# A change to a kernel

A Trainium2 kernel in raw Bass. Each change is traced through the code before it is run; then its result is given, and at the end why.

## The inputs

From the reference program:

~~~python
kernel_name = 'mk_gnn_preln_d4_gnn_r32_7e2ba3'
~~~

The reference program's inputs, by name, type and shape:

~~~text
x: float32 [3125, 128]
src: int32 [100000]
dst: int32 [100000]
edge_attr_16: float32 [100000, 16]
L0_gnn_Wl: float32 [128, 128]
L0_gnn_bl: float32 [128]
L0_gnn_Wr: float32 [128, 128]
L0_gnn_br: float32 [128]
L1_gnn_W: float32 [128, 128]
L1_gnn_a: float32 [4, 80]
L2_gnn_Ws: float32 [5, 128, 128]
L2_gnn_bs: float32 [5, 128]
L3_gnn_W: float32 [128, 128]
L3_gnn_b: float32 [128]
~~~

## The kernel

This version passes the check below. Parts that the changes do not touch are left out, as marked.

~~~python
import concourse.bass as bass
from concourse import mybir
from concourse.alu_op_type import AluOpType as ALU
from contextlib import ExitStack
import numpy as np
F32 = mybir.dt.float32
F16 = mybir.dt.float16
BF16 = mybir.dt.bfloat16
I32 = mybir.dt.int32
I16 = mybir.dt.int16
ACT = mybir.ActivationFunctionType
AX = mybir.AxisListType
P = 128
NODES = 3125
EDGES = 100000
D = 128
TILES = -(-NODES // P)
PAD_NODES = P * TILES
STEPS = -(-EDGES // P)
PAD_EDGES = P * STEPS
HEADS, HEAD_D, EDGE_F = 4, 32, 16
ROUNDS = 5
RING = 2
K = 17
CHUNKS = STEPS // K
LOOPS = CHUNKS // RING
assert K * CHUNKS == STEPS and LOOPS * RING == CHUNKS
KP = 3
KG = K - KP
PARTS = 3
HOT_TILES = 5
HOT_GROUPS = TILES // HOT_TILES
# ... lines 33 to 36 left out
ZERO_ROW = PAD_EDGES
SPARE = PAD_EDGES + 1
SCAN_ROWS = SPARE + P
WIDE = D + HEADS
PAYLOAD = 2 + HEADS
GROUP = 4
STEP_GROUPS = [(a, min(GROUP, K - a)) for a in range(0, K, GROUP)]
NSG = len(STEP_GROUPS)
TILE_GROUPS = [(a, min(GROUP, TILES - a)) for a in range(0, TILES, GROUP)]
NTG = len(TILE_GROUPS)
P_SAGE, P_ATT, P_MAX, P_GCN_S, P_GCN_D = 0, 1, 2, 2 + ROUNDS, 3 + ROUNDS
J_L, J_R, J_WH, J_CONV, J_GCN = 0, 1, 2, 3, 3 + ROUNDS
class Steps:
# ... lines 50 to 61 left out
    def enter(self, turn, per):
        self.outer.append((self.n, self.at, per))
        self.at, self.n = turn * per + self.value(), 0
# ... lines 65 to 68 left out
def build(nc, x, src, dst, edge_attr, Wl, Wr, W1, W2T, W3T, bl, br, b2, b3, att, out):
    es = ExitStack()
    with es:
        def sb(name, shape, dt=F32):
            return es.enter_context(nc.sbuf_tensor(name, shape, dt))
        def sem(name):
            return es.enter_context(nc.semaphore(name))
        table = nc.dram_tensor("table", (PAD_NODES, D), F32).ap()
        wide_table = nc.dram_tensor("wide_table", (PAD_NODES, WIDE), F32).ap()
        src_term_table = nc.dram_tensor("src_term_table", (PAD_NODES, HEADS), F32).ap()
        end_table = [nc.dram_tensor(f"end_table_{o}", (PAD_NODES, 1), F32).ap() for o in "sd"]
        payload_sorted = nc.dram_tensor("payload_sorted", (PAD_EDGES, PAYLOAD), F32).ap()
        src_term_at_start = nc.dram_tensor("src_term_at_start", (PAD_EDGES + PAD_NODES, HEADS), F32).ap()
        fetched_ids = [nc.dram_tensor(f"fetched_ids_{o}", (FETCHED, P), I16).ap() for o in "sd"]
        running = [nc.dram_tensor(f"running_{o}", (SCAN_ROWS, D), F32).ap() for o in "sd"]
        running_pk = [r[0:PAD_EDGES, :].rearrange("(p s) d -> p (s d)", s=STEPS) for r in running]
        X = sb("X", [P, TILES, D])
# ... lines 86 to 92 stand in the diff
        key = sb("key", [P, STEPS])
        dst_f = sb("dst_f", [P, STEPS])
        cont = [sb("cont_s", [P, STEPS]), sb("cont_d", [P, STEPS])]
        limit = sb("limit", [P, STEPS])
        sorted_sb = sb("sorted_sb", [P, STEPS, PAYLOAD])
        terms = sb("terms", [P, STEPS, HEADS])
        dst_hi, dst_lo = (terms[:].rearrange("p s h -> p (s h)")[:, h * STEPS:(h + 1) * STEPS] for h in range(2))
        def carver(tile):
            at = [0]
            def take(shape, dt=F32):
                words = -(-int(np.prod(shape)) * mybir.dt.size(dt) // 4)
                view = tile[:, at[0]:at[0] + words].bitcast(dt)[:, 0:int(np.prod(shape))]
                at[0] += words
                names = "abcd"[:len(shape)]
                return view.rearrange(f"p ({' '.join(names)}) -> p {' '.join(names)}",
                                      **dict(zip(names, shape))) if len(shape) > 1 else view
# ... lines 109 to 117 left out
        hi_hot_T = [take([GROUP, P], F16) for s in range(RING)]
        same_hi = [take([GROUP, P], F16) for s in range(RING)]
        attr = [take([K, EDGE_F]) for s in range(RING)]
        payload = [take([K, PAYLOAD]) for s in range(RING)]
# ... lines 122 to 132 stand in the diff
        node_id = sb("node_id", [P, TILES])
        gathered = [sb(f"gathered{s}", [P, K, WIDE]) for s in range(RING)]
        scanned = [sb(f"scanned{s}", [P, K, D]) for s in range(RING)]
        index_ring = [sb(f"index_ring{s}", [P, K], I32) for s in range(RING)]
        hi_hot = [scanned[s][:].rearrange("p k d -> p (k d)").bitcast(F16)[:, 0:K * P]
                  .rearrange("p (k n) -> p k n", k=K) for s in range(RING)]
        in_r = R[:].rearrange("p t d -> p (t d)").bitcast(F16)
# ... lines 140 to 155 left out
        attr_products = gathered[1][:].rearrange("p k w -> p (k w)")[:, 0:K * HEADS * EDGE_F]\
            .rearrange("p (k h f) -> p k h f", k=K, h=HEADS)
        degree = [sb("degree_s", [P, TILES]), sb("degree_d", [P, TILES])]
# ... lines 159 to 164 left out
        spare_row = sb("spare_row", [P, TILES])
# ... lines 166 to 171 left out
        fix_row = [sb("fix_row_s", [P, 1], I32), sb("fix_row_d", [P, 1], I32)]
# ... lines 173 to 181 left out
        logit = sb("logit", [P, K, HEADS])
        top = sb("top", [P, K])
        stat = sb("stat", [P, TILES])
        stat2 = sb("stat2", [P, TILES])
        dst_term = sb("dst_term", [P, TILES, HEADS])
        src_term = sb("src_term", [P, TILES, HEADS])
        first_terms = sb("first_terms", [P, HEADS])
        w_l, w_r, w_1, w_3 = (sb(n, [P, D]) for n in ("w_l", "w_r", "w_1", "w_3"))
        w_2 = sb("w_2", [P, ROUNDS, D])
        bias_l, bias_r, bias_3 = (sb(n, [P, D]) for n in ("bias_l", "bias_r", "bias_3"))
        bias_2 = sb("bias_2", [P, ROUNDS, D])
        att_w = sb("att_w", [P, HEADS, 2 * HEAD_D + EDGE_F])
        bank = [es.enter_context(nc.psum_tensor(f"bank{b}", [P, 512], F32)) for b in range(8)]
        delta_ps = bank[0][:, 0:TILES * (K + 1)].rearrange("p (t k) -> p t k", k=K + 1)
# ... lines 196 to 202 stand in the diff
        state_T_ps = bank[4][:, 0:P]
        joined_ps = bank[4][:, 0:P]
        unbroken_ps = bank[4][:, 0:P]
        id_rows_ps = bank[4][:, 0:P]
        fetched_ps = [[bank[b + j] for j in range(KP)] for b in (5, 1)]
# ... lines 208 to 211 left out
        vec = sem("vec")
# ... lines 213 to 217 left out
        counted = sem("counted")
# ... lines 219 to 251 left out
        state_ready = sem("state_ready")
# ... lines 253 to 255 left out
        fix_read = sem("fix_read")
        fix_made = sem("fix_made")
        fix_written = sem("fix_written")
        nodes_read = [sem(f"nodes_read{g}") for g in range(NTG)]
# ... lines 260 to 263 left out
        product_read = sem("product_read")
# ... lines 265 to 267 left out
        table_ready = sem("table_ready")
# ... lines 269 to 279 left out
        parts_ready = sem("parts_ready")
        ids_loaded = [sem(f"ids_loaded{s}") for s in range(RING)]
        node_hot_made = sem("node_hot_made")
# ... lines 283 to 286 left out
        elu_exp = sem("elu_exp")
# ... lines 288 to 296 left out
        def _(sp):
# ... lines 298 to 303 left out
            sp.dma_start(X[:], by_node(x)).then_inc(x_loaded, 16)
# ... lines 305 to 332 left out
            def store_ends(order):
                sp.wait_ge(ends_made, order + 1)
                with nc.allow_non_contiguous_dma(reason="a word of each node"):
                    sp.dma_start(by_node(end_table[order]), end[order][:].unsqueeze(2)).then_inc(ends_stored, 16)
            store_ends(0)
            def store_table(groups_before, rows):
                for g, (a, m) in enumerate(TILE_GROUPS):
                    sp.wait_ge(table_ready, groups_before + g + 1)
                    sp.dma_start(by_node(table)[:, a:a + m, :], rows[:, a:a + m, :]).then_inc(table_stored, 16)
# ... lines 342 to 357 left out
            with nc.allow_non_contiguous_dma(reason="four words of each node"):
                sp.dma_start(by_node(src_term_table), src_term[:]).then_inc(src_terms_stored, 16)
                sp.dma_start(by_node(wide_table)[:, :, 0:D], U[:]).then_inc(wide_stored, 16)
                sp.dma_start(by_node(wide_table)[:, :, D:WIDE], dst_term[:]).then_inc(wide_stored, 16)
            sp.wait_ge(src_terms_scattered, 16 * TILES)
            sp.dma_start(terms[:].rearrange("p s h -> p (s h)"),
                         src_term_at_start[0:PAD_EDGES, :].rearrange("(p s) h -> p (s h)", s=STEPS))\
                .then_inc(src_terms_loaded, 16)
            store_running(P_ATT, 0)
            store_table(NTG, U)
            with sp.Fori(0, ROUNDS - 1) as r:
                store_running(r + P_MAX, 1)
                store_table((r + 2) * NTG, U)
            store_running(P_MAX + ROUNDS - 1, 1)
            store_table((ROUNDS + 1) * NTG, H)
            store_running(P_GCN_S, 0)
            store_running(P_GCN_D, 1)
            sp.wait_ge(out_ready, 1)
            sp.dma_start(by_node(out), X[:]).then_inc(out_stored, 16)
            sp.wait_ge(out_stored, 16)
            sp.wait_ge(zeros_stored, 16 * 5)
            sp.wait_ge(table_stored, 16 * NTG * (ROUNDS + 2))
        @block.gpsimd
        def _(pool):
            pool.iota(iota_i[:], pattern=[[1, P]], base=0, channel_multiplier=0).then_inc(iota_made, 1)
            pool.iota(row_i[:], pattern=[[0, 1]], base=0, channel_multiplier=1).then_inc(iota_made, 1)
            def gather(out_, table_, index, done):
                pool.indirect_dma_start(out=out_, out_offset=None, in_=table_,
                                        in_offset=bass.IndirectOffsetOnAxis(ap=index, axis=0)).then_inc(done, 16)
            def scatter(table_, index, rows, done):
                pool.indirect_dma_start(out=table_, out_offset=bass.IndirectOffsetOnAxis(ap=index, axis=0),
                                        in_=rows, in_offset=None).then_inc(done, 16)
# ... lines 390 to 396 left out
            def read_first_ends(order):
                pool.wait_ge(ends_stored, 16 * (order + 1))
                pool.wait_ge(key0_made, order + 1)
                gather(end_of_first[order][:], end_table[order], key0_i[order][:], first_ends_read)
            def gather_edges(pass_no, order, table_, width):
                with pool.Fori(0, LOOPS) as i:
                    for s in range(RING):
                        n = i * RING + s + pass_no * CHUNKS
                        pool.wait_ge(rows_free, n + 1)
                        pool.tensor_copy(index_ring[s][:], ids[order][:, chunk(i * RING + s)]).then_inc(index_copied, 1)
                        pool.wait_ge(index_copied, n + 1)
                        pool.sem_inc(gathering, 1)
                        for k in range(KG):
                            gather(gathered[s][:, k, 0:width], table_, index_ring[s][:, k:k + 1], rows_gathered[s])
            def read_nodes(pass_no, order):
                pool.wait_ge(scan_slot_free, (pass_no + 1) * CHUNKS + RING)
                pool.sem_inc(gathering, 1)
                gather(fix_rows[:], running[order], fix_row[order][:], fix_read)
                pool.wait_ge(fix_made, pass_no + 1)
                pool.sem_inc(gathering, 1)
                scatter(running[order], fix_row[order][:], fix_rows[:], fix_written)
                pool.wait_ge(fix_written, (pass_no + 1) * 16)
                pool.sem_inc(gathering, 1)
                for g, (a, m) in enumerate(TILE_GROUPS):
# ... lines 421 to 429 stand in the diff
            for t in range(TILES):
                scatter(src_term_at_start, start_row[:, t:t + 1], src_term[:, t, :], src_terms_scattered)
            pool.wait_ge(src_terms_stored, 16)
# ... lines 433 to 435 left out
            gather_edges(P_ATT, 0, wide_table, WIDE)
            read_nodes(P_ATT, 0)
            pool.wait_ge(table_stored, 16 * NTG * 2)
            with pool.Fori(0, ROUNDS - 1) as r:
                gather_edges(r + P_MAX, 1, table, D)
                read_nodes(r + P_MAX, 1)
                pool.wait_ge(table_stored, r * (16 * NTG) + 16 * NTG * 3)
            gather_edges(P_MAX + ROUNDS - 1, 1, table, D)
            read_nodes(P_MAX + ROUNDS - 1, 1)
            pool.wait_ge(table_stored, 16 * NTG * (ROUNDS + 2))
            gather_edges(P_GCN_S, 0, table, D)
            read_nodes(P_GCN_S, 0)
            gather_edges(P_GCN_D, 1, table, D)
            read_nodes(P_GCN_D, 1)
        @block.tensor
        def _(pe):
            def count_begin(order):
                nc.tensor.matmul(count_ps[order], zeros_b[:], zeros_b[:, 0:TILES], start=True, stop=False)
            def count_chunk(order, m, s, his, los):
                pe.wait_ge(count_hot_made, m + 1 + order * CHUNKS)
                for k in range(K):
                    last = nc.tensor.matmul(count_ps[order], his[s][:, k, :], los[s][:, k, :], start=False, stop=False)
                last.then_inc(count_hot_used, 1)
            def count_end(order):
                nc.tensor.matmul(count_ps[order], zeros_b[:], zeros_b[:, 0:TILES], start=False, stop=True)\
                    .then_inc(counted, 1)
# ... lines 462 to 473 left out
            with pe.Fori(0, LOOPS) as i:
                for s in range(RING):
# ... lines 476 to 482 left out
                    for g in range(NSG + 2):
# ... lines 484 to 499 left out
                        if g >= 2:
# ... lines 501 to 506 left out
                            for j in range(m):
                                for part in range(2):
                                    nc.tensor.matmul(place_ps[:, a + j, :], hi_hot_T[r][:, j, :],
                                                     place_parts[s][:, part, :, a + j], start=part == 0, stop=False)
# ... lines 511 to 513 left out
            def spread_unbroken(order):
                pe.wait_ge(diag_made, order + 1)
                nc.tensor.matmul(unbroken_ps, ones[:], diag[:], start=True, stop=True).then_inc(unbroken_read, 1)
# ... lines 517 to 520 left out
            def fetch(pass_no, width, beside=None):
                def body(i, s):
                    n = i * RING + s + pass_no * CHUNKS
                    pe.wait_ge(fetched_copied, n + 1)
                    for g in range(HOT_GROUPS):
                        pe.wait_ge(node_hot_made, n * HOT_GROUPS + g + 1)
                        for b in range(HOT_TILES):
                            t = g * HOT_TILES + b
                            for j in range(KP):
                                last = nc.tensor.matmul(fetched_ps[s][j][:, 0:PARTS * width],
                                                        node_hot[g][:, b, j * P:(j + 1) * P], parts[:, t, :, 0:width],
                                                        start=t == 0, stop=t == TILES - 1)
                        last.then_inc(node_hot_used, 1)
                if beside:
                    pe.wait_ge(parts_ready, pass_no + 1)
                    for s in range(RING):
                        body(0, s)
                    with pe.Fori(0, LOOPS - 1) as i:
                        for s in range(RING):
                            beside(i * RING + s, s)
                            body(i + 1, s)
                    for s in range(RING):
                        beside((LOOPS - 1) * RING + s, s)
                    return
                with pe.Fori(0, LOOPS) as i:
                    pe.wait_ge(parts_ready, pass_no + 1)
                    for s in range(RING):
# ... lines 548 to 554 stand in the diff
                    ready(g)
                    if not (isinstance(job, int) and job == 0 and g < RING):
                        pe.wait_ge(tiles_T_copied, job * NTG + max(g - RING + 1, 0))
                    for j in range(m):
                        last = nc.tensor.transpose(hT_ps[g % RING][:, j, :], tiles[:, a + j, :], ident[:])
                    last.then_inc(tiles_T_made, 1)
                def products(g):
                    a, m = TILE_GROUPS[g]
                    pe.wait_ge(tiles_T_copied, job * NTG + g + 1)
                    if not (isinstance(job, int) and job == 0 and g < RING):
                        pe.wait_ge(product_read, job * NTG + max(g - RING + 1, 0))
                    for j in range(m):
                        last = nc.tensor.matmul(prod_ps[g % RING][:, j, :], hT[g % RING][:, j, :], weight,
                                                start=True, stop=True)
                    last.then_inc(product_made, 1)
                for g in range(NTG + 1):
                    if g < NTG:
                        transposes(g)
                    if g >= 1:
                        products(g - 1)
            def join(pass_no):
                pe.wait_ge(state_ready, pass_no + 1)
                nc.tensor.transpose(state_T_ps, state[:], ident[:]).then_inc(state_T_made, 1)
                pe.wait_ge(joined_T_made, pass_no + 1)
# ... lines 579 to 589 stand in the diff
            product(J_WH, H, w_1[:], inputs(3))
            spread_unbroken(1)
            fetch(P_ATT, WIDE)
            join(P_ATT)
            product(J_CONV, H, w_2[:, 0, :], inputs(4))
            with pe.Fori(0, ROUNDS - 1) as r:
                fetch(r + P_MAX, D)
                join(r + P_MAX)
                product(r + J_CONV + 1, R, w_2[:, bass.ds(r + 1, 1), :].rearrange("p a o -> p (a o)"),
                        lambda g: pe.wait_ge(silu_made, r * NTG + g + 1))
            for pass_no in (P_MAX + ROUNDS - 1, P_GCN_S, P_GCN_D):
                fetch(pass_no, D)
                join(pass_no)
            product(J_GCN, R, w_3[:], inputs(5))
        @block.scalar
        def _(act):
            act.wait_ge(constants_made, 1)
            act.sem_inc(hot_T_copied, RING)
            with act.Fori(0, LOOPS) as i:
                for s in range(RING):
                    n = i * RING + s
                    act.wait_ge(attr_used, n + 1)
                    act.dma_start(attr[s][:].rearrange("p k f -> p (k f)"),
                                  edge_attr.rearrange("(p s) f -> p (s f)", s=STEPS)[:, bass.ds(n * (K * EDGE_F), K * EDGE_F)])\
# ... lines 614 to 620 left out
            def transposed(job, g):
                a, m = TILE_GROUPS[g]
                act.wait_ge(tiles_T_made, job * NTG + g + 1)
                if not (isinstance(job, int) and job == 0 and g < RING):
                    act.wait_ge(product_made, job * NTG + max(g - RING + 1, 0))
                nc.scalar.activation(hT[g % RING][:, 0:m, :], hT_ps[g % RING][:, 0:m, :], ACT.Copy)\
                    .then_inc(tiles_T_copied, 1)
            def product(job):
                for g in range(NTG):
                    transposed(job, g)
            def root(n):
                act.wait_ge(squares_summed, n)
                nc.scalar.activation(stat2[:], stat[:], ACT.Sqrt).then_inc(roots_made, 1)
            def load_ids(order, m, s):
                act.dma_start(ids_row[s][:], fetched_ids[order].rearrange("(a c) p -> a (c p)", a=1)
                              [:, bass.ds(m * (KP * P), KP * P)].broadcast_to([P, KP * P])).then_inc(ids_loaded[s], 16)
            def copy_fetched(pass_no, order, width, next_order, attend=False):
                def body(i, s, ahead):
                    m = i * RING + s
                    n = m + pass_no * CHUNKS
                    act.wait_ge(node_hot_used, n * HOT_GROUPS + 2 * HOT_GROUPS)
                    act.wait_ge(fetched_summed, n + 1)
                    for j in range(KP):
# ... lines 644 to 648 left out
                    if attend:
                        act.wait_ge(logits_shifted, m + 1)
                        nc.scalar.activation(logit[:], logit[:], ACT.Exp).then_inc(exps_made, 1)
# ... lines 652 to 654 left out
                for s in range(RING):
                    body(LOOPS - 1, s, False)
                    if next_order is not None:
# ... lines 658 to 668 stand in the diff
            product(J_WH)
# ... lines 670 to 676 stand in the diff
                copy_fetched(r + P_MAX, 1, D, 1)
                for g in range(NTG + 1):
                    if g < NTG:
                        a, m = TILE_GROUPS[g]
                        act.wait_ge(nodes_read[g], r * (16 * m) + 16 * m * (P_MAX + 1))
                        nc.scalar.activation(R[:, a:a + m, :], R[:, a:a + m, :], ACT.Silu).then_inc(silu_made, 1)
                    if g >= 1:
                        transposed(r + J_CONV + 1, g - 1)
            copy_fetched(P_MAX + ROUNDS - 1, 1, D, 0)
            root(5)
            copy_fetched(P_GCN_S, 0, D, 1)
            copy_fetched(P_GCN_D, 1, D, None)
            root(6)
            product(J_GCN)
            act.wait_ge(gelu_input, 1)
            nc.scalar.activation(U[:], U[:], ACT.Gelu).then_inc(gelu_made, 1)
        @block.vector
        def _(dve):
            v = nc.vector
            step = Steps(dve, vec)
            tiles = lambda a: a[:].unsqueeze(2).broadcast_to([P, TILES, D])
# ... lines 698 to 716 left out
            def split(ids_i, ids_f, hi, lo):
                step(v.tensor_copy(ids_f[:], ids_i[:]))
                step(v.tensor_scalar(sorted_sb[:, :, 0].bitcast(I32), ids_f[:], 1.0 / TILES, -0.48, ALU.mult, ALU.add))
                step(v.tensor_copy(hi[:, 0:STEPS], sorted_sb[:, :, 0].bitcast(I32)))
                step(v.scalar_tensor_tensor(out=lo[:, 0:STEPS], in0=hi[:, 0:STEPS], scalar=-float(TILES), in1=ids_f[:],
                                            op0=ALU.mult, op1=ALU.add))
            split(src_i, key, src_hi, src_lo)
            def one_hot(hot, width, value, n):
                return v.tensor_tensor(hot, iota[:, 0:width].unsqueeze(1).broadcast_to([P, K, width]),
# ... lines 726 to 747 left out
            dve.wait_ge(counted, 1)
# ... lines 749 to 755 left out
            step(v.tensor_scalar(place_next[:], start[0][:], -float(HALF), None, ALU.add))
# ... lines 757 to 765 left out
            with dve.Fori(0, LOOPS) as i:
                step.enter(i, 9 * RING)
                for s in range(RING):
# ... lines 769 to 771 left out
                    step(v.tensor_tensor_scan(place_tables[s][:].rearrange("p t k -> p (t k)"),
                                              not_first[:].rearrange("p t k -> p (t k)"),
                                              bank[0][:, 0:TILES * (K + 1)], 0.0, ALU.mult, ALU.add))
                    step(v.tensor_copy(place_next[:], place_tables[s][:, :, K]))
                    step(v.tensor_copy(place_parts[s][:, 0], place_tables[s][:]))
                    step(v.tensor_tensor(place_parts[s][:, 1], place_tables[s][:], place_parts[s][:, 0], ALU.subtract))
# ... lines 778 to 782 left out
                    step(v.tensor_tensor(attr_products, attr[s][:].unsqueeze(2).broadcast_to([P, K, HEADS, EDGE_F]),
                                         att_w[:, :, 2 * HEAD_D:].unsqueeze(1).broadcast_to([P, K, HEADS, EDGE_F]),
                                         ALU.mult))
                    dve.sem_inc(attr_used, 1)
                    v.tensor_reduce(payload[s][:, :, 2:PAYLOAD], attr_products, AX.X, ALU.add)
                    v.tensor_copy(payload[s][:, :, 0], dst_f[:, chunk(n)])
                    v.tensor_copy(payload[s][:, :, 1], key[:, chunk(n)])
                    for g, (a, m) in enumerate(STEP_GROUPS):
# ... lines 791 to 793 left out
                        v.tensor_tensor(same_hi[r][:, 0:m, :], same_ps[r][:, 0:m, :],
                                        later[:].unsqueeze(1).broadcast_to([P, m, P]), ALU.mult)\
                            .then_inc(same_masked, 1)
                    dve.wait_ge(group_placed, n * NSG + NSG + RING)
                    step(v.tensor_tensor(place_products, place_ps, lo_hot[s], ALU.mult))
                    dve.sem_inc(places_read, 1)
                    step(v.tensor_reduce(place_sums[:], place_products, AX.X, ALU.add))
                    step(v.tensor_scalar(index_ring[s][:], place_sums[:], float(HALF), None, ALU.add))
                    dve.sem_inc(payload_made, 1)
                step.leave(LOOPS)
            def normalise(n):
# ... lines 805 to 812 stand in the diff
                step(v.reciprocal(stat[:], stat2[:]))
                step(v.scalar_tensor_tensor(out=H[:], in0=H[:], scalar=0.0, in1=tiles(stat), op0=ALU.max, op1=ALU.mult))
            def read_product(job, add):
                for g, (a, m) in enumerate(TILE_GROUPS):
                    dve.wait_ge(product_made, job * NTG + g + 1)
                    to, got = U[:, a:a + m, :], prod_ps[g % RING][:, 0:m, :]
                    (v.tensor_tensor(to, got, add(a, m), ALU.add) if add else v.tensor_copy(to, got))\
                        .then_inc(product_read, 1)
                    yield g
            def drained(generator):
                for _ in generator:
                    pass
            def product_done(job):
                dve.wait_ge(product_read, job * NTG + NTG)
            bias = lambda b: (lambda a, m: b.unsqueeze(1).broadcast_to([P, m, D]))
            dve.wait_ge(x_loaded, 16)
            normalise(1)
            dve.sem_inc(table_ready, NTG)
            dve.sem_inc(product_input, 1)
            def node_rows_of_steps(order):
                step(v.tensor_copy(id_columns[:].rearrange("p (c j) -> p c j", j=KP),
                                   ids[order][:].rearrange("p (c k) -> p c k", k=K)[:, :, KG:K]))
                for c, (a, m) in enumerate(ID_SPANS):
                    n = order * len(ID_SPANS) + c
                    dve.sem_inc(id_columns_made, 1)
                    dve.wait_ge(id_rows_T_made, n + 1)
                    if n:
# ... lines 840 to 853 stand in the diff
                v.tensor_tensor(cont[order][:, 0:1], key[:, 0:1], before, ALU.is_equal)
                step(v.tensor_copy(key0_i[order][:], key[:, 0:1]))
            def fixes(order):
                dve.wait_ge(first_ends_read, 16 * (order + 1))
                step(v.tensor_scalar(tmp_1[:], row[:], float(STEPS), float(STEPS), ALU.mult, ALU.add))
                step(v.tensor_tensor(tmp_2[:], end_of_first[order][:], tmp_1[:], ALU.is_le))
                step(v.tensor_tensor(tmp_2[:], tmp_2[:], cont[order][:, 0:1], ALU.mult))
                step(v.tensor_scalar(tmp_1[:], row[:], float(SPARE), None, ALU.add))
                step(v.scalar_tensor_tensor(out=tmp_3[:], in0=end_of_first[order][:], scalar=-1.0,
                                            in1=tmp_1[:], op0=ALU.add, op1=ALU.subtract))
                step(v.tensor_tensor(tmp_3[:], tmp_3[:], tmp_2[:], ALU.mult))
                step(v.tensor_tensor(fix_row[order][:], tmp_3[:], tmp_1[:], ALU.add))
                step(v.tensor_reduce(tmp_1[:], cont[order][:], AX.X, ALU.min))
                step(v.tensor_scalar(diag[:], ident[:], tmp_1[:], None, ALU.mult))
                dve.sem_inc(diag_made, 1)
                dve.wait_ge(unbroken_read, order + 1)
                step(v.tensor_copy(unbroken[order][:], unbroken_ps))
# ... lines 871 to 889 stand in the diff
                    step.begin(ins)
                    fill(1)
                    step.wait()
                filled(v.tensor_tensor(logit[:], gathered[s][:, :, D:WIDE], terms[:, chunk(n), :], ALU.add))
                filled(v.scalar_tensor_tensor(out=logit[:], in0=logit[:], scalar=0.2, in1=logit[:],
                                              op0=ALU.mult, op1=ALU.max))
                filled(v.tensor_reduce(top[:], logit[:], AX.X, ALU.max))
                filled(v.tensor_tensor(logit[:], logit[:], over(top), ALU.subtract))
# ... lines 898 to 900 left out
                filled(v.tensor_reduce(top[:], logit[:], AX.X, ALU.add))
                filled(v.reciprocal(top[:], top[:]))
                filled(v.tensor_tensor(logit[:], logit[:], over(top), ALU.mult))
                filled(v.tensor_tensor(scanned[s][:].rearrange("p k (h e) -> p k h e", h=HEADS),
                                       gathered[s][:, :, 0:D].rearrange("p k (h e) -> p k h e", h=HEADS),
                                       logit[:].unsqueeze(3).broadcast_to([P, K, HEADS, HEAD_D]), ALU.mult))
            def count_dst(m, s):
                dve.wait_ge(count_hot_used, m + 1 + CHUNKS)
                one_hot(dhi_hot[s], P, dst_hi, m)
                one_hot(dlo_hot[s], TILES, dst_lo, m).then_inc(count_hot_made, 1)
            def hots(pass_no, i, s, rows):
                n = i * RING + s + pass_no * CHUNKS
                for t in rows:
                    g, b = divmod(t, HOT_TILES)
                    if t == 0:
                        dve.wait_ge(ids_loaded[s], (i + 1) * 16 + pass_no * (16 * LOOPS))
                    if b == 0:
                        dve.wait_ge(node_hot_used, n * HOT_GROUPS + g + 1)
                    made = v.tensor_scalar(node_hot[g][:, b, :], ids_row[s][:], node_id[:, t:t + 1], None, ALU.is_equal)
                    if b == HOT_TILES - 1:
# ... lines 921 to 927 stand in the diff
                def body(i, s, ahead):
                    m = i * RING + s
                    n = m + pass_no * CHUNKS
                    dve.wait_ge(fetched_copied, n + 1 + RING)
                    rows = gathered[s][:, KG:K, 0:width]
                    part = lambda c: fetched[:, :, c * width:(c + 1) * width]
                    step(v.tensor_tensor(rows, part(0), part(1), ALU.add))
                    step(v.tensor_tensor(rows, rows, part(2), ALU.add))
                    dve.sem_inc(fetched_summed, 1)
                    if beside:
                        beside(m, s)
                    dve.wait_ge(rows_gathered[s], (i + 1) * (16 * KG) + pass_no * (16 * KG * LOOPS))
                    dve.wait_ge(scan_slot_free, n + 1)
                    hots_made = 0
                    def fill(rows):
                        nonlocal hots_made
                        upto = min(hots_made + rows, TILES)
# ... lines 945 to 947 left out
                    if message:
                        message(m, s, fill)
                    rest = TILES - hots_made
                    for k in range(K):
                        before = scanned[s][:, k - 1, :] if k else state[:]
                        row = (scanned if message else gathered)[s][:, k, 0:D]
                        step.wait()
                        step.begin(v.scalar_tensor_tensor(out=scanned[s][:, k, :], in0=before,
                                                          scalar=gate[:, bass.ds(m * K + k, 1)], in1=row,
                                                          op0=reset, op1=op))
                        fill(rest * (k + 1) // K - rest * k // K)
# ... lines 959 to 965 left out
                with dve.Fori(0, LOOPS - 1) as i:
                    step.enter(i, RING * (K + 3 + (8 if message else 0)))
                    for s in range(RING):
                        body(i, s, True)
                    step.leave(LOOPS - 1)
# ... lines 971 to 976 stand in the diff
                step(v.tensor_tensor_scan(joined_T[:, 1:], across[:], state_T_ps, neutral, reset, op))
                dve.sem_inc(joined_T_made, 1)
                dve.wait_ge(joined_made, pass_no + 1)
# ... lines 980 to 993 stand in the diff
            runs(1, tmp_1[:])
            dve.sem_inc(key0_made, 1)
            step(v.tensor_scalar(limit[:], cont[1][:], -0.5, None, ALU.add))
            step(v.tensor_scalar(limit[:], limit[:], BIG, 2.0, ALU.mult, ALU.mult))
            node_rows_of_steps(1)
            nodes(P_SAGE)
            step(v.tensor_scalar(tmp_t[:], degree[0][:], 1.0, None, ALU.max))
            step(v.reciprocal(tmp_t[:], tmp_t[:]))
            step(v.tensor_tensor(R[:], R[:], tiles(tmp_t), ALU.mult))
            dve.sem_inc(product_input, 1)
# ... lines 1004 to 1011 stand in the diff
            step(v.reciprocal(stat[:], stat[:]))
            step(v.tensor_tensor(U[:], U[:], tiles(stat), ALU.mult))
            step(v.tensor_tensor(X[:], X[:], U[:], ALU.add))
            normalise(3)
            dve.sem_inc(product_input, 1)
            drained(read_product(J_WH, None))
# ... lines 1018 to 1030 stand in the diff
            step(v.tensor_copy(terms[:, 0, :], first_terms[:]))
            for h in range(HEADS):
                step(v.tensor_tensor_scan(terms[:, :, h], cont[0][:], terms[:, :, h], 0.0, ALU.mult, ALU.add))
# ... lines 1034 to 1075 stand in the diff
            step(v.tensor_scalar(stat[:], stat[:], 1.0, None, ALU.max))
            dve.sem_inc(squares_summed, 1)
            dve.wait_ge(roots_made, 6)
            step(v.reciprocal(stat[:], stat2[:]))
            step(v.tensor_tensor(R[:], R[:], tiles(stat), ALU.mult))
            dve.sem_inc(product_input, 1)
            drained(read_product(J_GCN, bias(bias_3[:])))
            product_done(J_GCN)
            step(v.tensor_tensor(U[:], U[:], H[:], ALU.add))
            dve.sem_inc(gelu_input, 1)
            dve.wait_ge(gelu_made, 1)
            step(v.tensor_tensor(X[:], X[:], U[:], ALU.add))
# ... lines 1088 to 1090 left out
def kernel(**inputs):
# ... lines 1092 to 1094 left out
    a = {name: np.asarray(inputs[name]) for name in INPUTS}
    def padded(values, rows, fill):
        more = np.full((rows - values.shape[0],) + values.shape[1:], fill, values.dtype)
        return np.concatenate([values, more])
    a["x"] = padded(a["x"], PAD_NODES, 0)
    a["src"] = padded(a["src"], PAD_EDGES, PAD_NODES - 1)
    a["dst"] = padded(a["dst"], PAD_EDGES, PAD_NODES - 1)
    a["edge_attr_16"] = padded(a["edge_attr_16"], PAD_EDGES, 0)
# ... lines 1103 to 1108 left out
    for name in INPUTS:
        arrays[f"in_{name}"] = np.ascontiguousarray(a[name])
        args.append(nc.dram_tensor(f"in_{name}", a[name].shape, mybir.dt.from_np(a[name].dtype),
# ... lines 1112 to 1116 left out
~~~

## The check

Each version is built for the chip and then run in the instruction-level simulator with its race detector on. The run must end, and the outputs must be finite and agree with the reference within bounds. A version can fail by a data race, a semaphore race, a deadlock, NaN or inf, wrong values, a read of memory that it has not written, or a refusal by the build. The simulator fills memory that was never written with NaN and refuses most reads of bytes that still belong to an earlier tile.

## Change 1, to the kernel above

~~~diff
--- before.py
+++ after.py
@@ -86,7 +86,6 @@
         H = sb("H", [P, TILES, D])
         R = sb("R", [P, TILES, D])
         U = sb("U", [P, TILES, D])
-        V = sb("V", [P, TILES, D])
         src_i = sb("src_i", [P, STEPS], I32)
         dst_i = sb("dst_i", [P, STEPS], I32)
         ids = [dst_i, src_i]
@@ -122,11 +121,7 @@
         take = carver(region[:])
         parts = take([TILES, PARTS, WIDE], BF16)
         fetched = take([KP, PARTS * WIDE])
-        in_v = V[:].rearrange("p t d -> p (t d)").bitcast(BF16)
-        HOT_SIZE = HOT_TILES * KP * P
-        node_hot = [sb(f"node_hot{g}", [P, HOT_TILES, KP * P], BF16)[:] for g in range(2)] \
-            + [in_v[:, g * HOT_SIZE:(g + 1) * HOT_SIZE].rearrange("p (t e) -> p t e", t=HOT_TILES)
-               for g in range(HOT_GROUPS - 2)]
+        node_hot = [sb(f"node_hot{g}", [P, HOT_TILES, KP * P], BF16) for g in range(HOT_GROUPS)]
         ids_row = [sb(f"ids_row{s}", [P, KP * P], I16) for s in range(RING)]
         id_columns = sb("id_columns", [P, FETCHED])
         id_rows = sb("id_rows", [P, P], I16)
@@ -196,7 +191,7 @@
         place_ps = bank[1][:, 0:K * TILES].rearrange("p (k t) -> p k t", k=K)
         same_ps = [bank[3 + s][:, :].rearrange("p (j e) -> p j e", j=GROUP) for s in range(RING)]
         hot_T_ps = [bank[b][:, 0:256].bitcast(F16).rearrange("p (j e) -> p j e", j=GROUP) for b in (2, 5)]
-        count_ps = [bank[6][:, 0:TILES], bank[0][:, 0:TILES]]
+        count_ps = [bank[6][:, 0:TILES], bank[4][:, 0:TILES]]
         offset_ps = bank[4][:, 0:1]
         hT_ps = [bank[s][:, :].rearrange("p (j n) -> p j n", j=GROUP) for s in range(RING)]
         prod_ps = [bank[2 + s][:, :].rearrange("p (j o) -> p j o", j=GROUP) for s in range(RING)]
@@ -421,9 +416,9 @@
                     for t in range(a, a + m):
                         gather(R[:, t, :], running[order], last_row[order][:, t:t + 1], nodes_read[g])
             pool.wait_ge(zeros_stored, 16 * 5)
-            read_first_ends(0)
             pool.wait_ge(table_stored, 16 * NTG)
             gather_edges(P_SAGE, 0, table, D)
+            read_first_ends(0)
             read_nodes(P_SAGE, 0)
             read_first_ends(1)
             pool.wait_ge(src_terms_ready, 1)
@@ -548,7 +543,6 @@
                         body(i, s)
             pe.sem_inc(node_hot_used, HOT_GROUPS)
             transpose_ids(0)
-            spread_unbroken(0)
             def product(job, tiles, weight, ready):
                 def transposes(g):
                     a, m = TILE_GROUPS[g]
@@ -579,11 +573,13 @@
                 nc.tensor.transpose(joined_ps, joined_T[:, 0:P], ident[:]).then_inc(joined_made, 1)
             inputs = lambda n: (lambda g: pe.wait_ge(product_input, n) if g == 0 else None)
             pe.wait_ge(weights_loaded, 160)
-            product(J_L, H, w_l[:], inputs(1))
+            pe.wait_ge(node_hot_made, 1)
             count_begin(1)
             fetch(P_SAGE, D, lambda m, s: count_chunk(1, m, s, dhi_hot, dlo_hot))
             count_end(1)
+            spread_unbroken(0)
             join(P_SAGE)
+            product(J_L, H, w_l[:], inputs(1))
             offsets(2)
             transpose_ids(1)
             product(J_R, R, w_r[:], inputs(2))
@@ -658,11 +654,11 @@
                         load_ids(next_order, s, s)
             act.sem_inc(fetched_copied, RING)
             root(1)
-            product(J_L)
             act.wait_ge(ids_stored, 16 * len(ID_SPANS))
             for s in range(RING):
                 load_ids(0, s, s)
             copy_fetched(P_SAGE, 0, D, 0)
+            product(J_L)
             product(J_R)
             root(2)
             root(3)
@@ -670,7 +666,7 @@
             act.wait_ge(ids_stored, 16 * len(ID_SPANS) * 2)
             copy_fetched(P_ATT, 0, WIDE, 1, attend=True)
             act.wait_ge(elu_input, 1)
-            nc.scalar.activation(V[:], V[:], ACT.Exp).then_inc(elu_exp, 1)
+            nc.scalar.activation(U[:], U[:], ACT.Exp).then_inc(elu_exp, 1)
             root(4)
             product(J_CONV)
             with act.Fori(0, ROUNDS - 1) as r:
@@ -805,8 +801,8 @@
                 step(v.tensor_reduce(stat[:], X[:], AX.X, ALU.add))
                 step(v.tensor_scalar(stat[:], stat[:], 1.0 / D, None, ALU.mult))
                 step(v.tensor_tensor(H[:], X[:], tiles(stat), ALU.subtract))
-                step(v.tensor_tensor(V[:], H[:], H[:], ALU.mult))
-                step(v.tensor_reduce(stat[:], V[:], AX.X, ALU.add))
+                step(v.tensor_tensor(R[:], H[:], H[:], ALU.mult))
+                step(v.tensor_reduce(stat[:], R[:], AX.X, ALU.add))
                 step(v.tensor_scalar(stat[:], stat[:], 1.0 / D, 1e-5, ALU.mult, ALU.add))
                 dve.sem_inc(squares_summed, 1)
                 dve.wait_ge(roots_made, n)
@@ -840,14 +836,19 @@
                         dve.wait_ge(ids_stored, 16 * n)
                     step(v.tensor_copy(id_rows[0:m, :], id_rows_ps[0:m, :]))
                     dve.sem_inc(id_rows_made, 1)
-            def make_parts(pieces):
-                for a, rows, rest in pieces:
-                    part = lambda c: parts[:, :, c, a:a + rows.shape[-1]]
-                    step(v.tensor_copy(part(0), rows))
-                    step(v.tensor_tensor(rest, rows, part(0), ALU.subtract))
-                    step(v.tensor_copy(part(1), rest))
-                    step(v.tensor_tensor(rest, rest, part(1), ALU.subtract))
-                    step(v.tensor_copy(part(2), rest))
+            def split_parts(tiles_, a, rows, rest):
+                part = lambda c: parts[:, tiles_, c, a:a + rows.shape[-1]]
+                step(v.tensor_copy(part(0), rows))
+                step(v.tensor_tensor(rest, rows, part(0), ALU.subtract))
+                step(v.tensor_copy(part(1), rest))
+                step(v.tensor_tensor(rest, rest, part(1), ALU.subtract))
+                step(v.tensor_copy(part(2), rest))
+            def new_table(job, add):
+                for g in read_product(job, add):
+                    a, m = TILE_GROUPS[g]
+                    dve.wait_ge(product_read, job * NTG + g + 1)
+                    dve.sem_inc(table_ready, 1)
+                    split_parts(slice(a, a + m), 0, U[:, a:a + m, :], R[:, a:a + m, :])
                 dve.sem_inc(parts_ready, 1)
             def runs(order, before):
                 v.tensor_tensor(cont[order][:, 1:], key[:, 1:], key[:, 0:STEPS - 1], ALU.is_equal)
@@ -871,19 +872,16 @@
                 if order:
                     step(v.tensor_scalar(unbroken_limit[:], unbroken[1][:], -0.5, None, ALU.add))
                     step(v.tensor_scalar(unbroken_limit[:], unbroken_limit[:], BIG, 2.0, ALU.mult, ALU.mult))
+            split_parts(slice(0, TILES), 0, H[:], R[:])
+            dve.sem_inc(parts_ready, 1)
             dve.wait_ge(sorted_loaded, 32)
             step(v.tensor_copy(dst_i[:], sorted_sb[:, :, 0]))
             dve.sem_inc(rows_free, RING)
+            node_rows_of_steps(0)
+            step(v.tensor_scalar(node_id[:], spare_row[:], -float(PAD_EDGES), None, ALU.add))
             step(v.tensor_copy(key[:], sorted_sb[:, :, 1]))
             runs(0, key_before_f[:])
             dve.sem_inc(key0_made, 1)
-            node_rows_of_steps(0)
-            step(v.tensor_scalar(node_id[:], spare_row[:], -float(PAD_EDGES), None, ALU.add))
-            make_parts([(0, H[:], R[:])])
-            fixes(0)
-            drained(read_product(J_L, bias(bias_l[:])))
-            product_done(J_L)
-            step(v.tensor_tensor(U[:], U[:], bias_r[:].unsqueeze(1).broadcast_to([P, TILES, D]), ALU.add))
             def attention(n, s, fill):
                 over = lambda a: a[:].unsqueeze(2).broadcast_to([P, K, HEADS])
                 def filled(ins):
@@ -921,7 +919,7 @@
                         made.then_inc(node_hot_made, 1)
             def first_hots(pass_no):
                 hots(pass_no, 0, 0, range(TILES))
-            def scan_edges(pass_no, order, op, gate, message=None, beside=None):
+            def scan_edges(pass_no, order, op, gate, message=None, beside=None, before_join=None, more=True):
                 reset, neutral = (ALU.mult, 0.0) if op == ALU.add else (ALU.min, -BIG)
                 width = WIDE if message else D
                 node_hots = lambda i, s, rows: hots(pass_no, i, s, rows)
@@ -971,6 +969,8 @@
                 for s in range(RING):
                     body(LOOPS - 1, s, False)
                 step.wait()
+                if before_join:
+                    before_join()
                 dve.sem_inc(state_ready, 1)
                 dve.wait_ge(state_T_made, pass_no + 1)
                 across = unbroken[order] if op == ALU.add else unbroken_limit
@@ -980,14 +980,21 @@
                 dve.wait_ge(fix_read, (pass_no + 1) * 16)
                 step(v.tensor_tensor(fix_rows[:], fix_rows[:], joined_ps, op))
                 dve.sem_inc(fix_made, 1)
+                if more:
+                    first_hots(pass_no + 1)
             def nodes(pass_no):
                 for g, (a, m) in enumerate(TILE_GROUPS):
                     dve.wait_ge(nodes_read[g], 16 * m * (pass_no + 1))
             dve.sem_inc(fetched_summed, 1)
             first_hots(P_SAGE)
-            scan_edges(P_SAGE, 0, ALU.add, cont[0], beside=count_dst)
-            dve.wait_ge(counted, 2)
-            step(v.tensor_copy(degree[1][:], count_ps[1]))
+            def counts_and_fixes():
+                dve.wait_ge(counted, 2)
+                step(v.tensor_copy(degree[1][:], count_ps[1]))
+                fixes(0)
+            scan_edges(P_SAGE, 0, ALU.add, cont[0], beside=count_dst, before_join=counts_and_fixes)
+            drained(read_product(J_L, bias(bias_l[:])))
+            product_done(J_L)
+            step(v.tensor_tensor(U[:], U[:], bias_r[:].unsqueeze(1).broadcast_to([P, TILES, D]), ALU.add))
             bounds(1)
             step(v.tensor_copy(key[:], dst_f[:]))
             step(v.tensor_copy(tmp_1[:], key_before_i[:]))
@@ -1004,8 +1011,8 @@
             drained(read_product(J_R, lambda a, m: U[:, a:a + m, :]))
             product_done(J_R)
             step(v.tensor_scalar(U[:], U[:], 0.0, None, ALU.max))
-            step(v.tensor_tensor(V[:], U[:], U[:], ALU.mult))
-            step(v.tensor_reduce(stat[:], V[:], AX.X, ALU.add))
+            step(v.tensor_tensor(R[:], U[:], U[:], ALU.mult))
+            step(v.tensor_reduce(stat[:], R[:], AX.X, ALU.add))
             dve.sem_inc(squares_summed, 1)
             dve.wait_ge(roots_made, 2)
             step(v.tensor_scalar(stat[:], stat2[:], 1e-6, None, ALU.add))
@@ -1018,13 +1025,14 @@
             product_done(J_WH)
             for term, a0 in ((dst_term, HEAD_D), (src_term, 0)):
                 for h in range(HEADS):
-                    step(v.tensor_tensor(V[:, :, h * HEAD_D:(h + 1) * HEAD_D], U[:, :, h * HEAD_D:(h + 1) * HEAD_D],
+                    step(v.tensor_tensor(R[:, :, h * HEAD_D:(h + 1) * HEAD_D], U[:, :, h * HEAD_D:(h + 1) * HEAD_D],
                                          att_w[:, h, a0:a0 + HEAD_D].unsqueeze(1).broadcast_to([P, TILES, HEAD_D]),
                                          ALU.mult))
-                step(v.tensor_reduce(term[:], V[:].rearrange("p t (h e) -> p t h e", h=HEADS), AX.X, ALU.add))
+                step(v.tensor_reduce(term[:], R[:].rearrange("p t (h e) -> p t h e", h=HEADS), AX.X, ALU.add))
             dve.sem_inc(src_terms_ready, 1)
-            first_hots(P_ATT)
-            make_parts([(0, U[:], R[:]), (D, dst_term[:], R[:, :, 0:HEADS])])
+            split_parts(slice(0, TILES), 0, U[:], R[:])
+            split_parts(slice(0, TILES), D, dst_term[:], R[:, :, 0:HEADS])
+            dve.sem_inc(parts_ready, 1)
             fixes(1)
             dve.wait_ge(first_terms_read, 16)
             dve.wait_ge(src_terms_loaded, 16)
@@ -1034,42 +1042,32 @@
             step(v.tensor_tensor(terms[:], terms[:], sorted_sb[:, :, 2:PAYLOAD], ALU.add))
             scan_edges(P_ATT, 0, ALU.add, cont[0], attention)
             nodes(P_ATT)
-            step(v.tensor_scalar(V[:], R[:], 0.0, None, ALU.min))
+            step(v.tensor_scalar(U[:], R[:], 0.0, None, ALU.min))
             dve.sem_inc(elu_input, 1)
             dve.wait_ge(elu_exp, 1)
-            step(v.tensor_scalar(V[:], V[:], -1.0, None, ALU.add))
-            step(v.scalar_tensor_tensor(out=R[:], in0=R[:], scalar=0.0, in1=V[:], op0=ALU.max, op1=ALU.add))
+            step(v.tensor_scalar(U[:], U[:], -1.0, None, ALU.add))
+            step(v.scalar_tensor_tensor(out=R[:], in0=R[:], scalar=0.0, in1=U[:], op0=ALU.max, op1=ALU.add))
             step(v.tensor_tensor(X[:], X[:], R[:], ALU.add))
             normalise(4)
             dve.sem_inc(product_input, 1)
-            first_hots(P_MAX)
-            for g in read_product(J_CONV, bias(bias_2[:, 0, :])):
-                dve.wait_ge(product_read, J_CONV * NTG + g + 1)
-                dve.sem_inc(table_ready, 1)
-            make_parts([(0, U[:], R[:])])
+            new_table(J_CONV, bias(bias_2[:, 0, :]))
             with dve.Fori(0, ROUNDS - 1) as r:
-                step.enter(r, 1 + CHUNKS * (K + 3) + 2 + 5)
+                step.enter(r, 1 + CHUNKS * (K + 3) + 2 + 5 * NTG)
                 scan_edges(r + P_MAX, 1, ALU.max, limit)
-                first_hots(r + P_MAX + 1)
-                for g in read_product(r + J_CONV + 1,
-                                      lambda a, m: bias_2[:, bass.ds(r + 1, 1), :].broadcast_to([P, m, D])):
-                    dve.wait_ge(product_read, (r + J_CONV + 1) * NTG + g + 1)
-                    dve.sem_inc(table_ready, 1)
-                make_parts([(0, U[:], R[:])])
+                new_table(r + J_CONV + 1, lambda a, m: bias_2[:, bass.ds(r + 1, 1), :].broadcast_to([P, m, D]))
                 step.leave(ROUNDS - 1)
             scan_edges(P_MAX + ROUNDS - 1, 1, ALU.max, limit)
             nodes(P_MAX + ROUNDS - 1)
             step(v.tensor_tensor(X[:], X[:], R[:], ALU.add))
             normalise(5)
             dve.sem_inc(table_ready, NTG)
-            first_hots(P_GCN_S)
-            make_parts([(0, H[:], R[:])])
+            split_parts(slice(0, TILES), 0, H[:], R[:])
+            dve.sem_inc(parts_ready, 1)
             scan_edges(P_GCN_S, 0, ALU.add, cont[0])
-            first_hots(P_GCN_D)
             nodes(P_GCN_S)
             step(v.tensor_copy(U[:], R[:]))
             dve.sem_inc(parts_ready, 1)
-            scan_edges(P_GCN_D, 1, ALU.add, cont[1])
+            scan_edges(P_GCN_D, 1, ALU.add, cont[1], more=False)
             nodes(P_GCN_D)
             step(v.tensor_tensor(R[:], R[:], U[:], ALU.add))
             step(v.tensor_tensor(stat[:], degree[0][:], degree[1][:], ALU.add))
~~~

### Trace

**Step 1. Hunks in order.**
- `V` (25×128 fp32) goes, and `node_hot` becomes `HOT_GROUPS` = 5 separate tensors.
- `count_ps[1]` moves from bank 0 to bank 4, columns 0:25.
- Pool: `read_first_ends(0)` moves behind `gather_edges(P_SAGE, ...)`.
- PE: `spread_unbroken(0)` moves behind `count_end(1)`; `product(J_L)` moves behind `join(P_SAGE)`; a wait on `node_hot_made` is added.
- ACT: `product(J_L)` moves behind `copy_fetched(P_SAGE)`; the ELU exp works on `U`.
- DVE: squares and term products go to `R`; `make_parts` becomes `split_parts`/`new_table`, and its first call moves ahead of `sorted_loaded`; `fixes(0)` moves into `before_join`; `first_hots(pass_no + 1)` moves to the end of `scan_edges`; the step count becomes `5 * NTG`.

**Step 2. Space and shapes.** `V` frees 12800 bytes per partition. One hot group takes 5·384·2 = 3840 bytes, and three more come to 11520. The total shrinks by 1280 bytes. `node_hot[g]` is now a handle, and the printed users index it with three subscripts, which a handle takes.

**Step 3. Bank 4 for the count.** Does any matmul clear the open count group? Between `count_begin(1)` and `count_end(1)` PE issues only fetch matmuls, into banks 5,6,7 and 1,2,3, and count matmuls. The next bank 4 writer is `spread_unbroken(0)`, which waits `diag_made` ≥ 1. DVE raises that in `fixes(0)`, after `dve.wait_ge(counted, 2)` and the stepped copy of `count_ps[1]`, so the copy comes first. At the front, DVE's last read of `id_rows_ps` precedes `first_hots(P_SAGE)`, and `pe.wait_ge(node_hot_made, 1)` holds `count_begin(1)` until after it. That also covers DVE's reads of `same_ps[1]`. The Trainium skill makes any two engines in one bank and quadrant a collision; these two orders prevent it.

**Step 4. J_L after the join.** `hT_ps[1]` is bank 1 and `prod_ps` is banks 2,3, which are also `fetched_ps[1]`. Job 0 skips the free-bank wait for g < 2. ACT's last fetched copy raises `fetched_copied`; DVE's last body waits for it; DVE then raises `state_ready`, for which `join` waits before `product`. Bank reuse is therefore ordered. ACT and DVE take J_L at matching places, so no cycle arises there.

**Step 5. New uses of R and U.** In `new_table`, group g's rest slice of `R` is written after `product_made` for g, and that product needs the transposes of the same slice. Each group takes 5 steps, so 7 groups give 35, matching `5 * NTG`. The ELU write to `U` follows `nodes(P_ATT)`, long after the wide table was gathered. The `R` squares of the second norm follow `product_done(J_R)`. In `normalise(4)` and `normalise(5)`, `R` was already added into `X`.

**Step 6. Earlier hots.** `first_hots(P_ATT)` runs after the P_SAGE join. It waits `node_hot_used` ≥ 46·5+1 for g = 0; PE's initial 5 plus 230 uses gives 235, enough for all five groups. `ids_loaded[0]` needs 16 + 16·23, and the tail `load_ids(next_order, s, s)` of the preceding pass supplies it with order 0, which P_ATT uses. In the P_MAX loop the next order is 1, and for P_GCN_S it is 0. The last call passes `more=False`. Without `V`, `normalise` no longer touches the hots.

**Step 7. Does `fixes(0)` in `before_join` deadlock?** It waits `first_ends_read` ≥ 16. Pool issues that gather after its P_SAGE edge gathers, which need only `rows_free`. `key0_made` ≥ 1 comes before the scan. No cycle.

**Step 8. Is `fix_row[0]` written before Pool reads it?** The writer is DVE: `step(v.tensor_tensor(fix_row[order][:], tmp_3[:], tmp_1[:], ALU.add))`, now run after the last scan body and `step.wait()`. The reader is Pool: `gather(fix_rows[:], running[order], fix_row[order][:], fix_read)`. Its only printed wait before that is `pool.wait_ge(scan_slot_free, (pass_no + 1) * CHUNKS + RING)`, i.e. 48. That semaphore is a slot credit: DVE waits on it with n + 1 before filling slot n, so the credits follow the store of each scanned chunk, whose data is ready at the last scan row.

Nothing printed makes the 48th credit follow `fixes(0)`. Pool waits on neither `diag_made` nor `state_ready`; its `fix_made` wait comes only after the gather. In the former order `fixes(0)` preceded every scan row, so any chunk's store implied the fix rows. Now the last store and the eight steps of `fixes(0)` run side by side: DVE still waits for `counted`, copies the degree and works through `tmp_1`, `tmp_2`, `tmp_3` while SP may store the last chunk. The store body is left out; only a credit tied to `state_ready` could rescue this. On the printed lines it is a data race, and an early read would take unwritten indices.

**Step 9. Does the early `split_parts` disturb the scatters?** `parts` is carved from `region[:]` at offset 0 and covers 25·3·132·2 = 19800 bytes. `payload` comes from an earlier `take`; its tile and offset are in lines left out, but the second carver restarts and so suggests sharing. Pool's last payload scatters start after the last `payload_made`. DVE formerly waited `sorted_loaded` ≥ 32 before writing `parts`; now it writes after only `normalise(1)`, whose printed waits concern `x_loaded` and `roots_made`. If payload lies within those 19800 bytes, the scatter's source read races with the parts write. The offset is not printed, so this remains possible.

**Step 10. Weighing.** Banks, counts and product order close. Two orders were lost: the write of `fix_row[0]` against Pool's index read, and `parts` against the last payload scatter. The first rests on printed waits and is the stronger; the second would be met earlier if the carve overlaps. Both are data races. The remaining doubt is the hidden store body and carve offsets. The forecast is that the race detector reports unordered accesses.

Verdict before the run: it fails with a data race (chance of passing: 36 in 100).

### Result

The version failed with a data race.

~~~text
RaceCondition: Single-core race (core 0)
READ(fix_row_s) without proper synchronization with prior op WRITE(fix_row_s) which is DVE instruction #3200, but this READ is only synchronized with DVE instructions through #3191.
Prior Instruction I-6002 : DVE TensorTensor wait:S[vec]>=1401 out=[dt.int32@fix_row_s_set:[[1, 128], [1, 1]]] in=[dt.float32@tmp_3_set:[[1, 128], [1, 1]], dt.float32@tmp_1_set:[[1, 128], [1, 1]]] op=AluOpType.add  update:S[vec]++1
Current Instruction I-662 :  PL DMACopy out=[dt.float32@fix_rows_set:[[128, 128], [1, 128]]] in=[dt.float32@running_s_set:[[128, 100225], [1, 128]], dt.int32@fix_row_s_set:[[1, 128], [1, 1]], R[Pool_last_index_660]] queue=qPoolDynamic mode=Copy oob_is_err=True cce_op=AluOpType.bypass single_packet=False ant_dge_precooked=False  update:S[fix_read]+=16
~~~

## Trying a fix

Step 8 found this: Pool's gather I-662 reads fix_row_s, covered through DVE #3191, while fixes(0) writes it in #3200. A repair must order Pool after that write; diag_made, raised behind it for either order, serves every read_nodes call in one line.

~~~diff
--- before.py
+++ after.py
@@ -406,4 +406,5 @@
             def read_nodes(pass_no, order):
                 pool.wait_ge(scan_slot_free, (pass_no + 1) * CHUNKS + RING)
+                pool.wait_ge(diag_made, order + 1)
                 pool.sem_inc(gathering, 1)
                 gather(fix_rows[:], running[order], fix_row[order][:], fix_read)
~~~

The wait puts both index reads behind the write of fix_row. No cycle arises: Pool issues read_first_ends(0) earlier, and fixes(0) needs only that and counted before diag_made. Both increments come from DVE in order, so the uncounted second one is safe. No space or step count changes. The remaining risk is a later fault that the first one hid, in the moved J_L product, the earlier hots or the reuse of R and U; the trace closes most of these. Chance of passing: 84 in 100.

The patched version passed the check.

The run confirms that no fault remained behind this one in the simulator; the patched version was not run on a chip. The patch cures the fault. It orders slightly more than needed, since `diag_made` also follows the `tmp_1` reduction and the `diag` write; the gather has to follow the steps up to the `fix_row` write in any case. A wait on `state_ready` at the same place would also cover the write.

## Why change 1 failed

The deciding rule, that engines are ordered only by semaphores, is the Trainium skill's ("Trainium Architecture — The Big Picture"). In the passing kernel `fixes(0)` stood before the scan, so the slot credits for which Pool waited likely covered the fix rows too; the code that gives them is left out. Without the added wait, Pool on a chip could gather with whatever `fix_row_s` held before its first write; how often that would happen was not tried.

The trace in hindsight. The forecast was right. Step 8 decided it, with the reported buffer, engines and missing wait. It rested partly on the left-out store body; the message settles that no hidden credit covered the write.

Step 8, "Its only printed wait before that": this is true only inside `read_nodes`. Pool's earlier waits, such as those on `rows_free`, `ends_stored` and `key0_made`, are printed too, but none of them follows the `fix_row` write. "Only a credit tied to `state_ready` could rescue this" is too narrow: one tied to `diag_made` would do as well, and the patch waits on that semaphore.

Step 8, "the eight steps of `fixes(0)`": seven steps lead up to and include the `fix_row` write, ten run in the whole call for order 0 (the two under `if order:` are skipped); eight is reached only with the degree copy.

Step 5, "that product needs the transposes of the same slice": this holds for the products in the loop, which transpose `R`. `product(J_CONV, H, ...)` transposes `H`; there `R` is free because it was already added into `X`, so the conclusion stands.

Step 7, edge gathers "need only `rows_free`": they also wait for `index_copied`, and Pool waits for `table_stored` before them. The conclusion of no cycle stands.

Step 9 left the carve offsets open. The patched version keeps the early `split_parts` and passed, so the check finds no such race there; the chip is not settled by that. Step 10 therefore claims too much with "Two orders were lost" and "Both are data races": only the `fix_row[0]` race was shown.

To carry over. When a producer is moved behind a loop, check each consumer on another engine that relied on a credit from that loop: the credit covers only what is ordered before it is raised, so the consumer needs another wait that covers the moved write.
